# A change to a kernel

A Trainium2 kernel in Tile. Each change is traced through the code before it is run; then its result is given, and at the end why.

## The inputs

The reference program's inputs, by name, type and shape:

~~~text
x: float32 [16, 256, 28, 28]
L0_conv_centroids1: float32 [256, 16, 9]
L0_conv_wsub1: float32 [256, 9, 256]
L0_conv_bn1_gamma: float32 [256]
L0_conv_bn1_beta: float32 [256]
L0_conv_bn1_mean: float32 [256]
L0_conv_bn1_var: float32 [256]
L0_conv_centroids2: float32 [256, 16, 9]
L0_conv_wsub2: float32 [256, 9, 256]
L0_conv_bn2_gamma: float32 [256]
L0_conv_bn2_beta: float32 [256]
L0_conv_bn2_mean: float32 [256]
L0_conv_bn2_var: float32 [256]
L0_conv_se_w1: float32 [256, 16]
L0_conv_se_b1: float32 [16]
L0_conv_se_w2: float32 [16, 256]
L0_conv_se_b2: float32 [256]
~~~

## The kernel

This version passes the check below. Parts that the changes do not touch are left out, as marked.

~~~python
from contextlib import ExitStack
import concourse.bass as bass
import concourse.tile as tile
from concourse import mybir
from concourse.masks import make_block_diagonal
from concourse._compat import with_exitstack
F32 = mybir.dt.float32
I32 = mybir.dt.int32
U32 = mybir.dt.uint32
AF = mybir.ActivationFunctionType
ALU = mybir.AluOpType
AX = mybir.AxisListType
PSUM = bass.MemoryType.PSUM
DRAM = bass.MemoryType.DRAM
P = 128
H = W = 28
HW = H * W
PW = 30
NPAD = PW * PW
RT = 14
N = RT * W
PTW = RT * PW
K = 16
S = 9
NS = 9
NST = 18
GN_EPS = 1e-5
BN_EPS = 1e-5
SHIFT = 75.0
LIM = 1.0e36
CLIM = 64.0
MAPC = 7
HROW = NPAD - 1
NPT = 2
NQ = {"pair": 14, "one": 4}
KO = (8, 4, 5, 6, 7, 0, 1, 2, 3)
BLOCKS = ((0, 0), (0, 1), (1, 1), (1, 0))
SLOTS = {"A11": (0, 0), "A12": (1, 0), "S3": (0, 1), "A22": (1, 1), "S1": None, "S2": None, "S4": None}
PRODUCTS = {
    5: ("A11", 0, KO), 6: ("S1", 0, KO[:3]), 7: ("S1", 0, KO[3:]), 8: ("S3", 1, KO), 9: ("S2", 0, KO),
    10: ("S4", 2, KO), 11: ("A12", 3, KO), 12: ("A22", 0, KO),
}
LAST = {0: (12, 2.05), 1: (8, 2.05), 2: (10, 2.05), 3: (11, 2.9)}
def digits(h):
    g, j = h & 7, h >> 3
    return g >> 1, g & 1, j >> 2, j & 3
def tap_row(s):
    dy, dx = divmod(s, 3)
    return dy + (0, 8, 3)[dx]
BIAS_ROW = 11
def rows_of(m, c, a):
    r, c4, mm = c >> 1, 2 * (c & 1) + a, m & 3
    return r, c4, mm, 16 * r + 4 * mm + c4, 16 * (1 - r) + 4 * mm + c4
# ... lines 54 to 74 left out
):
    nc = tc.nc
    B, C, _ = x.shape
    NB = C // P
    RED = se_w1.shape[1]
    const = ctx.enter_context(tc.tile_pool(name="const", bufs=1))
    dram = ctx.enter_context(tc.tile_pool(name="dram", bufs=1, space=DRAM))
    small = ctx.enter_context(tc.tile_pool(name="small", bufs=2))
    p_ring = ctx.enter_context(tc.tile_pool(name="p_ring", bufs=4, space=PSUM))
    gmat = const.tile([P, P], F32, name="gmat")
    make_block_diagonal(nc, gmat, 8)
    ctx.enter_context(tc.manual_schedule())
    def banks(name):
        return p_ring.tile([P, 2, 512], F32, tag="ps", name=name)
    def bank(name):
        return banks(name)[:, 0, :]
    def view(t, off, dims):
        return bass.AP(t.tensor, t.offset + off, [list(d) for d in dims])
    home1 = [dram.tile([C, 2, HROW], F32, name=f"home1_{b}") for b in range(B)]
    home2 = [dram.tile([C, 2, HROW], F32, name=f"home2_{b}") for b in range(B)]
    home1.append(dram.tile([C, 2, HROW], F32, name="home1_x"))
    home2.append(dram.tile([C, 2, HROW], F32, name="home2_x"))
    d_wd = [dram.tile([P, 1024], F32, name=f"d_wd{l}") for l in range(2)]
    d_cwa = dram.tile([P, 1024], F32, name="d_cwa")
    d_cwb = dram.tile([P, 1024], F32, name="d_cwb")
    d_sk = dram.tile([C, S * K], F32, name="d_sk")
    d_ks = dram.tile([C, S * K], F32, name="d_ks")
    d_wa = dram.tile([2 * C, 4 * C], F32, name="d_wa")
    d_wb = dram.tile([C, C], F32, name="d_wb")
    d_ws = {n: dram.tile([P, NS, P], F32, name=f"d_w{n}") for n in ("S1", "S2", "S3", "S4")}
    d_sc = dram.tile([1, C], F32, name="d_sc")
    d_h0 = dram.tile([C, NPAD], F32, name="d_h0")
    nc.scalar.preload_act_table_set("natural_log_exp_and_others")
    io = ctx.enter_context(tc.tile_pool(name="io", bufs=1))
    wpool = ctx.enter_context(tc.tile_pool(name="wpool", bufs=1))
    epool = ctx.enter_context(tc.tile_pool(name="epool", bufs=6))
    rpool = ctx.enter_context(tc.tile_pool(name="rpool", bufs=2))
    xs = {}
    def load_x(b, spare=False):
        if spare:
            t = epool.tile([P, 4, N], F32, tag="e", name="e").rearrange("p i n -> p (i n)")
            t = t.rearrange("p (b n) -> p b n", b=NB)
        else:
            t = io.tile([P, NB, HW], F32, tag="xt", name="xt")
        nc.sync.dma_start(t, x[b].rearrange("(b p) n -> p b n", p=P))
        xs[b] = t
    def load_x0(k):
        if k == 0:
            xs[0] = io.tile([P, NB, HW], F32, tag="xt", name="xt")
        nc.sync.dma_start(xs[0][:, k], x[0, k * P : (k + 1) * P])
    load_x0(0)
    def load(ap, name, eng=None):
        t = const.tile(list(ap.shape), ap.dtype, name=name)
        (eng or nc.sync).dma_start(t, ap)
        return t
    wts = {}
    def load_wd(l, hh, eng=None):
        t = wpool.tile([P, 4, 4, 32], F32, tag=f"wd{hh}", name=f"wd{hh}")
        src = wd1 if l is None else d_wd[l]
        (eng or nc.sync).dma_start(t.rearrange("p a b c -> p (a b c)"), src[:, 512 * hh : 512 * hh + 512])
        wts["wd", hh] = t
    def load_cw(l, hh, eng=None):
        for n, src in (("cwa", cwa1 if l == 0 else d_cwa), ("cwb", cwb1 if l == 0 else d_cwb)):
            t = wpool.tile([P, 4, 4, 32], F32, tag=f"{n}{hh}", name=f"{n}{hh}")
            (eng or nc.sync).dma_start(t.rearrange("p a b c -> p (a b c)"), src[:, 512 * hh : 512 * hh + 512])
            wts[n, hh] = t
    wl = {n: wpool.tile([P, NS, P], F32, name=f"w_{n}") for n in SLOTS}
    def load_w(l, n, eng=None):
        hh, o = SLOTS[n]
        t = wl[n]
        eng = eng or nc.sync
        if l == 0:
            eng.dma_start(t, ws1[:, NS * hh : NS * hh + NS, o * P : (o + 1) * P])
        else:
            eng.dma_start(t[:, 0:8, :], view(d_wa, hh * 8 * P * C + o * P, [[C, P], [P * C, 8], [1, P]]))
            eng.dma_start(t[:, 8, :], d_wb[hh * P : hh * P + P, o * P : (o + 1) * P])
    def load_s(n):
        nc.sync.dma_start(wl[n], d_ws[n])
    def combine(n):
        a, b, op = {
            "S1": ("S3", "A22", ALU.add), "S2": ("S1", "A11", ALU.subtract),
            "S4": ("A12", "S2", ALU.subtract), "S3": ("A11", "S3", ALU.subtract),
        }[n]
        (nc.gpsimd if n in ("S2", "S4") else nc.vector).tensor_tensor(wl[n], wl[a], wl[b], op)
# ... lines 159 to 163 left out
    load_wd(None, 1)
    load_w(0, "A11")
    vecs = load(vec, "vecs", nc.gpsimd)
    w1_sb = const.tile([P, NB, 2 * RED], F32, name="w1_sb")
    w2_sb = const.tile([2 * RED, P], F32, name="w2_sb")
    b1_sb = const.tile([2 * RED, 1], F32, name="b1_sb")
    halves = const.tile([2 * RED, NB], F32, name="halves")
    nc.gpsimd.memset(halves, 0.0)
    nc.gpsimd.memset(halves[:RED, 0:1], 1.0)
    nc.gpsimd.tensor_scalar(halves[:, 1:2], halves[:, 0:1], -1.0, 1.0, op0=ALU.mult, op1=ALU.add)
    def load_se():
        for k in range(NB):
            nc.sync.dma_start(w1_sb[:, :, k * RED : (k + 1) * RED], se_w1.rearrange("(b p) r -> p b r", p=P))
            nc.sync.dma_start(w2_sb[k * RED : (k + 1) * RED], se_w2[:, k * P : (k + 1) * P])
            nc.sync.dma_start(b1_sb[k * RED : (k + 1) * RED], se_b1.rearrange("(p o) -> p o", o=1))
# ... lines 179 to 184 left out
    pts = [const.tile([P, 8, PTW], F32, name=f"pt{i}") for i in range(NPT)]
    hpads = [io.tile([P, NPAD], F32, tag="pc", name="hpad", bufs=4) for _ in range(NB)]
    xpads = [io.tile([P, NPAD], F32, tag="pc", name="xpad", bufs=4) for _ in range(NB)]
    qs = {
        "pair": [const.tile([P, 2, N], F32, name=f"qp{i}") for i in range(NQ["pair"])],
        "one": [const.tile([P, N], F32, name=f"qo{i}") for i in range(NQ["one"])],
    }
    nc.gpsimd.tensor_scalar(gmat, gmat, 1.0 / 8.0, None, op0=ALU.mult)
    mhalf = const.tile([P, NB], F32, name="mhalf")
    nc.gpsimd.memset(mhalf, -0.5)
    nc.vector.memset(xpads[0], 0.0)
    nc.gpsimd.memset(xpads[1], 0.0)
    def rsqrt(dst, src, eps, n):
        t = small.tile([P, n], F32, name="rs_t")
        nc.gpsimd.tensor_scalar(t, src, eps, None, op0=ALU.add)
        nc.gpsimd.tensor_tensor(dst, t, mhalf[:, :n], ALU.pow)
    nb2_sb = const.tile([P, NB], F32, name="nb2_sb")
    half_sum = const.tile([P, N], F32, name="half_sum")
    wsum = const.tile([P, 8 * B], F32, name="wsum")
    bn = []
    def setup_bn():
        nc.vector.tensor_scalar_mul(nb2_sb, vecs[:, :, 8], -1.0)
        for l in range(2):
            ga, be, mu, va = (vecs[:, :, 4 * l + i] for i in range(4))
            sc = const.tile([P, NB], F32, name=f"bnsc{l}")
            sh = const.tile([P, NB], F32, name=f"bnsh{l}")
            rsqrt(sc, va, BN_EPS, NB)
            nc.vector.tensor_mul(sc, sc, ga)
            nc.vector.tensor_mul(sh, mu, sc)
            nc.vector.tensor_sub(sh, be, sh)
            bn.append((sc, sh))
    cst = const.tile([P, 64], F32, name="cst")
    def center_sq(wf, c0, w, eng=None):
        sq = rpool.tile([P, N], F32, tag="r", name="sq")
        (eng or nc.vector).tensor_mul(sq[:, :w], wf[:, c0 : c0 + w], wf[:, c0 : c0 + w])
        return sq
    def center_add(wf, c0, w, sq):
        ps = bank("sqp")
        nc.tensor.matmul(ps[:, :w], lhsT=nhalf_sb, rhs=sq[:, :w], start=True, stop=True)
        nc.vector.tensor_add(wf[:, c0 : c0 + w], wf[:, c0 : c0 + w], ps[:, :w])
    def center_mean(wf, n, eng=None):
        g = wf.rearrange("p (g k) -> p g k", k=K)
        nc.vector.tensor_reduce(cst[:, : n // K], g, axis=AX.X, op=ALU.add)
        nc.vector.tensor_scalar_mul(cst[:, : n // K], cst[:, : n // K], 1.0 / K)
        (eng or nc.vector).tensor_sub(g, g, cst[:, : n // K].unsqueeze(2).to_broadcast([P, n // K, K]))
    def center(wf, n):
        for c0 in range(0, n, 256):
            center_add(wf, c0, 256, center_sq(wf, c0, 256))
        center_mean(wf, n)
    def keep_wd(hh):
        nc.gpsimd.dma_start(d_wd[0][:, 512 * hh : 512 * hh + 512], wts["wd", hh].rearrange("p a b c -> p (a b c)"))
    nrm = const.tile([P, B + 1, 3, NB], F32, name="nrm")
    gst = {}
    def gn_stats(b, k):
        if k == 0:
            gst[b] = (
                small.tile([P, NB, 2, 6], F32, name="gn_st"),
                small.tile([P, NB, 2], F32, name="gn_mv"),
            )
        st, mv = gst[b]
        for i in range(2):
            nc.vector.bn_stats(st[:, k, i, :], xs[b][:, k, i * (HW // 2) : (i + 1) * (HW // 2)])
        nc.vector.bn_aggr(mv[:, k, :], st[:, k])
    def gn_mean(b, k0=0, n=NB):
        st, mv = gst[b]
        ps = bank("gnp")[:, : 2 * n]
        nc.tensor.matmul(
            ps, lhsT=gmat, rhs=mv[:, k0 : k0 + n].rearrange("p b t -> p (b t)"), start=True, stop=True
        )
        gm = small.tile([P, NB, 2], F32, name="gn_gm")
        nc.vector.tensor_copy(gm[:, :n].rearrange("p b t -> p (b t)"), ps)
        dv = small.tile([P, NB], F32, name="gn_dv")
        nc.vector.tensor_sub(dv[:, :n], mv[:, k0 : k0 + n, 0], ps.rearrange("p (b t) -> p b t", t=2)[:, :, 0])
        nc.vector.tensor_mul(dv[:, :n], dv[:, :n], dv[:, :n])
        gst[b, "m"] = gm, dv
    def gn_var(b, k0=0, n=NB):
        gm, dv = gst.pop((b, "m"))
        ps = bank("gnp")[:, :n]
        nc.tensor.matmul(ps, lhsT=gmat, rhs=dv[:, :n], start=True, stop=True)
        var = small.tile([P, NB], F32, name="gn_var")
        nc.vector.tensor_add(var[:, :n], gm[:, :n, 1], ps)
        mean, rstd, shift = (nrm[:, b, i, k0 : k0 + n] for i in range(3))
        nc.vector.tensor_copy(mean, gm[:, :n, 0])
        rsqrt(rstd, var[:, :n], GN_EPS, n)
        nc.gpsimd.tensor_tensor(shift, mean, rstd, ALU.mult)
        nc.gpsimd.tensor_scalar(shift, shift, -1.0, None, op0=ALU.mult)
    def grid(t):
        return t.rearrange("p (r w) -> p r w", w=PW)
    def gn_apply(b, k):
        nc.scalar.activation(
            grid(xpads[k])[:, 1 : H + 1, 1 : W + 1], xs[b][:, k].rearrange("p (r w) -> p r w", w=W), AF.Identity,
            bias=nrm[:, b, 2, k : k + 1], scale=nrm[:, b, 1, k : k + 1],
        )
    def twice(t):
        return view(t, 0, [t.ap[0], [1, 2], [1, HROW]])
    def to_home1(b, k, half=None):
        if k == NB - 1:
            xs.pop(b)
        p0, p1 = (0, P) if half is None else (64 * half, 64 * half + 64)
        nc.sync.dma_start(home1[b][k * P + p0 : k * P + p1], twice(xpads[k][p0:p1]))
    def patches(u, p, single=None):
        hm = (home1 if u["l"] == 0 else home2)[u["b"]]
        at0 = ((u["hh"] * P + 8 * 8 * p) * 2) * HROW + RT * u["t"] * PW
        pt = u["pt", p]
        for dy in range(3):
            nc.sync.dma_start(
                pt[dy::8, :, : PTW - 2],
                view(hm, at0 + dy * PW, [[HROW, 16], [16 * HROW, 8], [1, PTW - 2]]),
            )
            (single or nc.sync).dma_start(
                pt[3 + dy :: 16, :, : PTW - 2],
                view(hm, at0 + dy * PW + 2, [[2 * HROW, 8], [16 * HROW, 8], [1, PTW - 2]]),
            )
    def logits(u, mm):
# ... lines 299 to 311 left out
    def exps(u, mm):
        eg = epool.tile([P, 4, N], F32, tag="e", name="e")
        for i, bk in enumerate(u.pop(("lg", mm))):
            nc.scalar.activation(eg[:, 2 * i : 2 * i + 2, :], bk[:, :, :N], AF.Exp, scale=2.0)
        u["e", mm] = eg
    def wide_copy(u, mm):
        eg = epool.tile([P, 4, N], F32, tag="e", name="e")
        for i, bk in enumerate(u.pop(("lg", mm))):
            nc.scalar.copy(eg[:, 2 * i : 2 * i + 2, :], bk[:, :, :N])
        u["e", mm] = eg
    def wide_turn(u, mm):
        z = io.tile([P, 4 * N], F32, tag="pb", name="z")
        nc.vector.transpose(z, u["e", mm].rearrange("p i n -> p (i n)"))
        mx = small.tile([P, N // 4], F32, name="mx", bufs=1)
        zk = z.rearrange("p (g k) -> p g k", k=K)
        nc.vector.tensor_reduce(mx, zk, axis=AX.X, op=ALU.max)
        u["z", mm] = z, mx
    def wide_sub(u, mm):
        z, mx = u["z", mm]
        zk = z.rearrange("p (g k) -> p g k", k=K)
        nc.gpsimd.tensor_tensor(zk, zk, mx.unsqueeze(2).to_broadcast([P, N // 4, K]), ALU.subtract)
    def wide_back(u, mm):
        z, _ = u.pop(("z", mm))
        nc.vector.transpose(u["e", mm].rearrange("p i n -> p (i n)"), z)
    def wide_exp(u, mm):
        eg = u["e", mm].rearrange("p i n -> p (i n)")
        nc.scalar.activation(eg, eg, AF.Exp, scale=2.0)
    def num_a(u, mm):
        bs = banks("na")
        es = u["e", mm]
        for i in range(4):
            for r in range(2):
                nc.tensor.matmul(
                    bs[32 * i : 32 * i + 32, r, :N],
                    lhsT=wts["cwa", u["hh"]][64 * r : 64 * r + 64, mm, i, :],
                    rhs=es[64 * r : 64 * r + 64, i, :],
                    start=True, stop=True,
                )
        u["na", mm] = bs
    def num_b(u):
        bs = banks("nb")
        for mm in range(4):
# ... lines 354 to 363 left out
    def split_b(u):
        b0 = u["nb"][:, 0]
        r = rpool.tile([P, N], F32, tag="r", name="r")
        nc.scalar.activation(r, b0[:, :N], AF.Identity, bias=zero, scale=m_hi)
        q = qs["one"][u["qi", 4]]
        nc.scalar.activation(q, b0[:, :N], AF.Identity, bias=zero, scale=m_lo)
        u["r"] = r
        u["q", 8] = q
    def join_b(u):
        b1 = u.pop("nb")[:, 1]
        r, q, w = u["r"], u["q", 8], u["w"]
        nc.vector.scalar_tensor_tensor(
            r, b1[:, :N], m_lo, r, op0=ALU.mult, op1=ALU.add, accum_out=wsum[:, w : w + 1]
        )
        nc.vector.scalar_tensor_tensor(q, b1[:, :N], m_hi, q, op0=ALU.mult, op1=ALU.add)
    def recip_dve(u):
        nc.vector.reciprocal(u["r"], u["r"])
    def mask_of(k):
        if k == 8:
            return [(xx + 16) % 32 for xx in range(32)]
        mm, r = divmod(k, 2)
        return [16 * (1 - r) + 4 * mm + (xx >> 3) for xx in range(32)]
    def spread(u, mm):
        if mm == 4:
            rb = rpool.tile([P, N], F32, tag="rb1", name="rb1", bufs=1)
            nc.vector.stream_shuffle(rb, u["r"], mask_of(8))
        else:
            rb = rpool.tile([P, 2, N], F32, tag="rb", name="rb", bufs=4)
            for r in range(2):
                nc.vector.stream_shuffle(rb[:, r, :], u["r"], mask_of(2 * mm + r))
        u["rb", mm] = rb
    def pair(u, mm):
        return qs["pair"][u["qi", mm]]
    def scale_q(u, mm):
        q = u["q", 8] if mm == 4 else pair(u, mm)
        nc.gpsimd.tensor_tensor(q, q, u.pop(("rb", mm)), ALU.mult)
    def copy_a(u, mm):
        for r in range(2):
            u["q", 2 * mm + r] = pair(u, mm)[:, r, :]
        nc.scalar.copy(pair(u, mm), u.pop(("na", mm))[:, :, :N])
    def scale_a(u, mm):
        rb = u.pop(("rb", mm))
        for r in range(2):
            u["q", 2 * mm + r] = pair(u, mm)[:, r, :]
        nc.vector.tensor_mul(pair(u, mm), u.pop(("na", mm))[:, :, :N], rb)
    accs = {}
    def product(key, us, w, ks, first=True, last=True):
        if first:
            accs[key] = bank("acc")
        for n, k in enumerate(ks):
            nc.tensor.matmul(
                accs[key][:, :N], lhsT=wl[w][:, k, :], rhs=us["q", k],
                start=first and n == 0, stop=last and n == len(ks) - 1,
            )
    def mix(out_u, mm, in0, in1):
        if mm == 4:
            nc.gpsimd.tensor_tensor(out_u["q", 8], in0["q", 8], in1["q", 8], ALU.subtract)
        else:
            nc.gpsimd.tensor_tensor(pair(out_u, mm), pair(in0, mm), pair(in1, mm), ALU.subtract)
    ys = {}
    def region(l, b, o, t):
        if l == 0:
            return grid(hpads[o])[:, 1 + RT * t : 1 + RT * t + RT, 1 : W + 1]
        if (b, o) not in ys:
            ys[b, o] = io.tile([P, HW], F32, tag="pc", name="y", bufs=4)
        return ys[b, o][:, N * t : N * t + N]
    def acc_of(l, key):
        a = accs[key][:, :N]
        return a.rearrange("p (r w) -> p r w", w=W) if l == 0 else a
    def half(l):
        return half_sum.rearrange("p (r w) -> p r w", w=W) if l == 0 else half_sum
    def place(l, b, o):
        return half(l) if o is None else region(l, b, *o)
    def acc_copy(l, b, dst, key):
        nc.scalar.copy(place(l, b, dst), acc_of(l, key))
        accs.pop(key)
    def acc_add(l, b, dst, key, other=(), op=ALU.add, pop=True):
        other = place(l, b, dst if other == () else other)
        if op == ALU.add:
            nc.vector.tensor_tensor(place(l, b, dst), acc_of(l, key), other, op)
        else:
            nc.vector.tensor_tensor(place(l, b, dst), other, acc_of(l, key), op)
        if pop:
            accs.pop(key)
    def reg_add(l, b, dst, a0, a1):
        nc.gpsimd.tensor_tensor(place(l, b, dst), place(l, b, a0), place(l, b, a1), ALU.add)
    def norm_out(l, b, o, t, src=None):
        sc, sh = bn[l]
# ... lines 452 to 455 left out
        else:
            if (b, "sum") not in ys:
                ys[b, "sum"] = small.tile([P, NB, 2], F32, name="ysum")
# ... lines 459 to 462 left out
    def norm_both(b, o):
        sc, sh = bn[1]
        if o == 0:
            ys[b, "sum"] = small.tile([P, NB, 2], F32, name="ysum")
        nc.scalar.activation(
            ys[b, o], ys[b, o], AF.Identity, bias=sh[:, o : o + 1], scale=sc[:, o : o + 1],
            accum_out=ys[b, "sum"][:, o, 0:1],
        )
    idx = {}
    def to_home2(b, o, r, src=None):
        nc.gpsimd.indirect_dma_start(
            out=home2[b].rearrange("c u n -> (c u) n"),
            out_offset=bass.IndirectOffsetOnAxis(ap=idx["col", o, 5 + r][:, 0:1], axis=0),
            in_=(hpads[o] if src is None else src)[:, r : r + HROW], in_offset=None,
        )
    score = const.tile([P, NB], F32, name="score")
    posn = const.tile([P, NB], F32, name="posn")
    csum = const.tile([P, NB], F32, name="csum")
    def code_load(o):
        c2 = io.tile([P, 1568], F32, tag="pb", name="c2")
        nc.sync.dma_start(c2[:, : S * K], sk2[o * P : (o + 1) * P, :])
        idx["c2"] = c2
    def code_spread(o):
        c2 = idx.pop("c2")
        mean = small.tile([P, S], F32, name="cmean")
        g = c2[:, : S * K].rearrange("p (s k) -> p s k", k=K)
        d = c2[:, 256 : 256 + S * K].rearrange("p (s k) -> p s k", k=K)
        nc.vector.tensor_reduce(csum[:, o : o + 1], c2[:, : S * K], axis=AX.X, op=ALU.max)
        nc.vector.tensor_scalar_mul(c2[:, 512 : 512 + S * K], c2[:, : S * K], -1.0)
        m2 = small.tile([P, 1], F32, name="cm2")
        nc.vector.tensor_reduce(m2, c2[:, 512 : 512 + S * K], axis=AX.X, op=ALU.max)
        nc.vector.tensor_max(csum[:, o : o + 1], csum[:, o : o + 1], m2)
        nc.vector.tensor_reduce(mean, g, axis=AX.X, op=ALU.add)
        nc.vector.tensor_scalar_mul(mean, mean, 1.0 / K)
        nc.vector.tensor_sub(d, g, mean.unsqueeze(2).to_broadcast([P, S, K]))
        nc.vector.tensor_scalar_max(c2[:, 256 : 256 + S * K], c2[:, 256 : 256 + S * K], 0.0)
        pk = small.tile([P, K], F32, name="pk")
        nc.vector.tensor_reduce(
            pk, c2[:, 256 : 256 + S * K].rearrange("p (s k) -> p k s", k=K), axis=AX.X, op=ALU.add
        )
        nc.vector.tensor_reduce(posn[:, o : o + 1], pk, axis=AX.X, op=ALU.max)
    def rank_score(o):
        nc.vector.tensor_reduce(score[:, o : o + 1], hpads[o], axis=AX.X, op=ALU.max)
        nc.vector.tensor_mul(score[:, o : o + 1], score[:, o : o + 1], posn[:, o : o + 1])
    def rank_keep(o):
        nc.sync.dma_start(view(d_sc, o * P, [[1, P], [1, 1]]), score[:, o : o + 1])
    def h0_keep(o):
        nc.sync.dma_start(d_h0[o * P : (o + 1) * P, :], hpads[o])
    def rank_row():
        row = io.tile([P, 1568], F32, tag="pb", name="row")
        nc.sync.dma_start(row[:, :C], view(d_sc, 0, [[0, P], [1, C]]))
        nc.sync.dma_start(row[:, C : 3 * C], before)
        idx["row"] = row
    def rank_make(o):
        row = idx["row"]
        eq, gt = row[:, 768:1024], row[:, 1024:1280]
        s = score[:, o : o + 1]
        nc.vector.scalar_tensor_tensor(
            eq, row[:, :C], s, row[:, C * (1 + o) : C * (2 + o)], op0=ALU.is_equal, op1=ALU.mult
        )
        nc.vector.scalar_tensor_tensor(gt, row[:, :C], s, eq, op0=ALU.is_gt, op1=ALU.add)
        rf = small.tile([P, 1], F32, name="rf")
        nc.vector.tensor_reduce(rf, gt, axis=AX.X, op=ALU.add)
        ri = small.tile([P, 1], U32, name="ri", bufs=2)
        nc.vector.tensor_copy(ri, rf)
        idx["rank", o] = ri
    def rank_look(o):
        t = const.tile([P, MAPC], U32, name=f"idx{o}")
        nc.gpsimd.indirect_dma_start(
            out=t, out_offset=None, in_=ids,
            in_offset=bass.IndirectOffsetOnAxis(ap=idx["rank", o][:, 0:1], axis=0),
        )
        idx[o] = t
    def rank_cols(o):
        for col in range(MAPC):
            c = const.tile([P, 1], U32, name=f"col{o}{col}")
            nc.gpsimd.tensor_copy(c, idx[o][:, col : col + 1])
            idx["col", o, col] = c
    def scatter(dst, col, o, src):
        nc.gpsimd.indirect_dma_start(
            out=dst, out_offset=bass.IndirectOffsetOnAxis(ap=idx["col", o, col][:, 0:1], axis=0),
            in_=src, in_offset=None,
        )
    pw = {}
    def stage():
        pw["st"] = io.tile([P, 1568], F32, tag="pb", name="st")
        return pw["st"]
    def h0_load(o):
        nc.sync.dma_start(stage()[:, :NPAD], d_h0[o * P : (o + 1) * P, :])
    def h0_put(o, r):
        to_home2(0, o, r, pw["st"])
    def codes_load(o):
        st = stage()
        nc.sync.dma_start(st[:, : S * K], sk2[o * P : (o + 1) * P, :])
        nc.sync.dma_start(st[:, 256 : 256 + S * K], ks2[o * P : (o + 1) * P, :])
    def codes_put(o, i):
        scatter((d_sk, d_ks)[i], i, o, pw["st"][:, 256 * i : 256 * i + S * K])
    def sub_load(o, part):
        n = 4 * C if part < 2 else C
        nc.sync.dma_start(stage()[:, :n], wsub2[o * P : (o + 1) * P, part * 4 * C : part * 4 * C + n])
    def sub_put(o, part):
        n = 4 * C if part < 2 else C
        scatter(d_wa if part < 2 else d_wb, 2 + part, o, pw["st"][:, :n])
    def prep_wd0():
        st = stage()
        nc.gpsimd.memset(st[:, :512], 0.0)
        for s in range(S):
            nc.sync.dma_start(
                st[tap_row(s) :: 16, :512].rearrange("p (a k) -> p a k", k=K),
                view(d_sk, s * K, [[S * K, 8], [8 * S * K, 32], [1, K]]),
            )
    def prep_wd1():
        st = pw["st"]
        f = st[:, 512:1536].rearrange("p (g a k) -> p g a k", a=2, k=K)
        for a in range(2):
            nc.vector.tensor_scalar(
                f[:, :, a, :], st[:, :512].rearrange("p (g k) -> p g k", k=K),
                m_wd[:, a : a + 1], None, op0=ALU.mult,
            )
    def prep_wd2(part):
        pw["sq"] = center_sq(pw["st"][:, 512:1536], 384 * part, min(384, 1024 - 384 * part), nc.gpsimd)
    def prep_wd3(part):
        center_add(pw["st"][:, 512:1536], 384 * part, min(384, 1024 - 384 * part), pw["sq"])
    def prep_wd4():
        st = pw.pop("st")
        center_mean(st[:, 512:1536], 1024, nc.gpsimd)
        f = st[:, 512:1536].rearrange("p (g n) -> p g n", n=32)
        nc.gpsimd.tensor_sub(f, f, kbias.unsqueeze(1).to_broadcast([P, 32, 32]))
        nc.sync.dma_start(d_wd[1], st[:, 512:1536])
    def prep_cw0():
        st = stage()
        for g in range(8):
            nc.sync.dma_start(
                st[16 * g : 16 * g + 16, : 32 * S].rearrange("p (g s) -> p g s", s=S),
                view(d_ks, g * 32 * S * K, [[S, K], [S * K, 32], [1, S]]),
            )
    def prep_cwa():
        st = pw["st"]
        src = st[:, : 32 * S].rearrange("p (g s) -> p g s", s=S)
        f = st[:, 512:1536].rearrange("p (g n) -> p g n", n=32)
        for c in range(4):
            nc.vector.tensor_scalar(f[:, :, 8 * c : 8 * c + 8], src[:, :, 0:8], m_cw[:, c : c + 1], None, op0=ALU.mult)
        nc.sync.dma_start(d_cwa, st[:, 512:1536])
    def prep_cwb(part):
        st = pw["st"]
        src = st[:, : 32 * S].rearrange("p (m i s) -> p m i s", i=4, s=S)
        f = st[:, 512:1536].rearrange("p (m i n) -> p m i n", i=4, n=32)
        for m in range(2 * part, 2 * part + 2):
            nc.gpsimd.tensor_copy(f[:, m], m_b[:, m % 4, :].unsqueeze(1).to_broadcast([P, 4, 32]))
            nc.gpsimd.tensor_mul(f[:, m], f[:, m], src[:, m, :, 8:9].to_broadcast([P, 4, 32]))
            nc.gpsimd.tensor_add(f[:, m], f[:, m], ones_b[:, m % 4, :].unsqueeze(1).to_broadcast([P, 4, 32]))
        if part == 3:
            pw.pop("st")
            nc.sync.dma_start(d_cwb, st[:, 512:1536])
    def sums_load(k0):
        st = stage()
        n = min(2, NS - k0)
        for hh in range(2):
            for o in range(2):
                at0 = 256 * (2 * hh + o)
                if n == 2:
                    nc.sync.dma_start(
                        st[:, at0 : at0 + 256].rearrange("p (s n) -> p s n", n=P),
                        view(d_wa, (hh * 8 + k0) * P * C + o * P, [[C, P], [P * C, 2], [1, P]]),
                    )
                else:
                    nc.sync.dma_start(st[:, at0 : at0 + P], d_wb[hh * P : hh * P + P, o * P : (o + 1) * P])
    def sums_put(k0):
        st = pw.pop("st")
        n = min(2, NS - k0)
        f = {w: st[:, 256 * i : 256 * i + P * n] for i, w in enumerate(("A11", "A21", "A12", "A22", "S1"))}
        for dst, a, b, op in (
            ("S1", "A21", "A22", ALU.add), ("A21", "A11", "A21", ALU.subtract),
            ("A22", "S1", "A11", ALU.subtract), ("A12", "A12", "A22", ALU.subtract),
        ):
            nc.gpsimd.tensor_tensor(f[dst], f[a], f[b], op)
        for n0, w in (("S1", "S1"), ("S3", "A21"), ("S2", "A22"), ("S4", "A12")):
            nc.sync.dma_start(d_ws[n0][:, k0 : k0 + n, :], f[w].rearrange("p (s n) -> p s n", n=P))
    se = {}
    def se_hidden(b):
        ysum = ys[b, "sum"]
        ps = bank("sep")[: 2 * RED, :1]
# ... lines 645 to 650 left out
        hid = small.tile([2 * RED, 1], F32, name="se_hid")
        nc.scalar.activation(hid, ps, AF.Relu, bias=b1_sb, scale=1.0 / HW)
        se[b] = small.tile([2 * RED, NB], F32, name="se_hh")
        nc.scalar.activation(se[b], halves, AF.Copy, scale=hid)
    def se_gate(b):
        ps = bank("sep")[:, :NB]
        nc.tensor.matmul(ps, lhsT=w2_sb, rhs=se[b], start=True, stop=True)
        gt = small.tile([P, NB], F32, name="se_gt")
        for k in range(NB):
            nc.scalar.activation(
                gt[:, k : k + 1], ps[:, k : k + 1], AF.Exp, bias=nb2_sb[:, k : k + 1], scale=-1.0
            )
        nc.vector.tensor_scalar_add(gt, gt, 1.0)
        nc.vector.reciprocal(gt, gt)
        se[b] = gt
    def finish_gate(b, k):
        y = ys[b, k]
        nc.scalar.activation(y, y, AF.Copy, scale=se[b][:, k : k + 1])
    def finish_norm(b, k):
        if k == 0:
            if b == B - 1:
                ys[b, "t"] = epool.tile([P, 4, N], F32, tag="e", name="xn").rearrange("p i n -> p (i n)")
            else:
                ys[b, "t"] = io.tile([P, 1568], F32, tag="pb", name="xn")
        nc.scalar.activation(
            ys[b, "t"][:, HW * k : HW * k + HW], xs[b][:, k], AF.Identity,
            bias=nrm[:, b, 2, k : k + 1], scale=nrm[:, b, 1, k : k + 1],
        )
    def finish_sum(b, k):
        nc.gpsimd.tensor_tensor(ys[b, k], ys[b, k], ys[b, "t"][:, HW * k : HW * k + HW], ALU.add)
        if k == NB - 1:
            ys.pop((b, "t"))
    def finish_relu(b, k):
        nc.scalar.activation(ys[b, k], ys[b, k], AF.Relu)
    def finish_add(b, k):
        nc.gpsimd.tensor_tensor(ys[b, k], ys[b, k], xs[b][:, k], ALU.add)
    def finish_fast(b, k):
        y = ys[b, k]
        t = ys[b, "t"][:, HW * k : HW * k + HW]
        nc.vector.scalar_tensor_tensor(y, y, se[b][:, k : k + 1], t, op0=ALU.mult, op1=ALU.add)
        if k == NB - 1:
            ys.pop((b, "t"))
        nc.vector.scalar_tensor_tensor(y, y, 0.0, xs[b][:, k], op0=ALU.max, op1=ALU.add)
    def store(b, k, dst=None, eng=None):
        (eng or nc.sync).dma_start(out[b, k * P : (k + 1) * P, :] if dst is None else dst, ys.pop((b, k)))
        if k == NB - 1:
            se.pop(b)
            xs.pop(b)
            ys.pop((b, "sum"))
    fl = const.tile([P, 4], F32, name="fl")
    fi = const.tile([1, 1], I32, name="fi")
    def flags():
        ok = epool.tile([P, 4, N], F32, tag="e", name="ok").rearrange("p i n -> p (i n)")
        ok = ok[:, : 16 * B].rearrange("p (a n) -> p a n", a=2)
        nc.vector.tensor_scalar(ok[:, 0], wsum, LIM, None, op0=ALU.is_le)
        nc.vector.tensor_scalar(ok[:, 1], wsum, 0.0, None, op0=ALU.is_ge)
        nc.vector.tensor_reduce(fl[:, 0:1], ok.rearrange("p a n -> p (a n)"), axis=AX.X, op=ALU.min)
        nc.vector.tensor_scalar(fl[:, 0:1], fl[:, 0:1], -1.0, 1.0, op0=ALU.mult, op1=ALU.add)
        nc.vector.tensor_reduce(fl[:, 2:3], csum, axis=AX.X, op=ALU.max)
        nc.vector.tensor_scalar(fl[:, 2:3], fl[:, 2:3], CLIM, None, op0=ALU.is_gt)
        nc.vector.tensor_add(fl[:, 0:1], fl[:, 0:1], fl[:, 2:3])
        nc.vector.memset(fl[:, 3:4], 1.0)
    def flag_sum():
        ps = bank("flp")[:, :1]
        nc.tensor.matmul(ps[0:1], lhsT=fl[:, 3:4], rhs=fl[:, 0:1], start=True, stop=True)
        nc.vector.tensor_copy(fi, ps[0:1])
    jobs = {}
    def at(cl, sub, f, *a, **kw):
        jobs.setdefault((cl, sub), []).append((f, a, kw))
    blocks = []
    for l in range(2):
        for b in range(B):
            for r, (hh, t) in enumerate(BLOCKS):
                blocks.append({"l": l, "b": b, "t": t, "hh": hh, "r": r})
    homes = []
    for j, u in enumerate(blocks):
        gi, g = 8 * (j // 4), 2 * j
        for mm in range(5):
            kind = "one" if mm == 4 else "pair"
            homes.append(((g + 3, 1.1) if 2 <= mm < 4 else (g + 2, 1.4), 1, j, mm, kind))
            homes.append(((gi + LAST[u["r"]][0], LAST[u["r"]][1]), 0, j, mm, kind))
    free = {kind: list(range(n)) for kind, n in NQ.items()}
    for _, alloc, j, mm, kind in sorted(homes):
        if alloc:
            blocks[j]["qi", mm] = free[kind].pop(0)
        else:
            free[kind].append(blocks[j]["qi", mm])
    for j, u in enumerate(blocks):
        g = 2 * j
        u["w"] = j
        wide = u["l"] == 1 and u["hh"] == 0
        for p in range(2):
            u["pt", p] = pts[p]
            at(g + p - NPT, 0.5, patches, u, p, nc.gpsimd if 0 < g + p < 5 else None)
            for q in range(2):
                mm = 2 * p + q
                at(g + p, 0.1 + 0.1 * q, logits, u, mm)
                if wide and mm == 0:
                    at(g, 0.12, wide_copy, u, mm)
                    at(g, 0.9, wide_turn, u, mm)
                    at(g, 0.95, wide_sub, u, mm)
                    at(g + 1, 0.3, wide_back, u, mm)
                    at(g + 1, 0.9, wide_exp, u, mm)
                else:
                    at(g + p, 0.12 + 0.1 * q, exps, u, mm)
        h = g + 2 if j else 1
        at(h, 1.3, num_b, u)
        at(h, 1.4, split_b, u)
        at(h, 1.5, join_b, u)
        at(h, 1.6, recip_dve, u)
        at(h, 1.7, spread, u, 4)
        at(h, 1.71, scale_q, u, 4)
        for mm in range(2):
            at(h, 1.35, num_a, u, mm)
            at(h, 1.45, copy_a, u, mm)
            at(h + 1, 1.8 + 0.01 * mm, spread, u, mm)
            at(h + 1, 1.8 + 0.01 * mm, scale_q, u, mm)
        for mm in range(2, 4):
            at(*((h, 1.8) if mm == 2 else (h + 1, 0.05)), spread, u, mm)
            at(h + 1, 1.0, num_a, u, mm)
            at(h + 1, 1.1, scale_a, u, mm)
    for l in range(2):
        for b in range(B):
            n = l * B + b
            g = 8 * n
            us = blocks[4 * n : 4 * n + 4]
            for c, (w, r, ks) in PRODUCTS.items():
                at(g + c - (c == 5 and n == 0), 2.0, product, (n, c), us[r], w, ks)
            for mm in (4, 2, 3, 0, 1):
                at(g + 5, 2.5, mix, us[0], mm, us[1], us[0])
                at(g + 7, 2.5 if mm < 2 else 1.75, mix, us[1], mm, us[2], us[1])
                at(*((g + 7, 2.6) if n < B - 1 else (g + 8, 1.0)), mix, us[0], mm, us[2], us[0])
                at(g + 10, 1.0, mix, us[0], mm, us[0], us[3])
            c11, c12, c21, c22 = (0, 0), (0, 1), (1, 0), (1, 1)
            at(g + (6 if n else 5), 0.0, acc_copy, l, b, c11, (n, 5))
            at(g + 7, 0.0, acc_copy, l, b, None, (n, 6))
            at(g + 8, 0.0, acc_add, l, b, None, (n, 7))
            at(g + 9, 0.0, acc_add, l, b, c21, (n, 8), c11)
            at(g + 10, 0.0, acc_add, l, b, c22, (n, 9), c11, pop=False)
            at(g + 10, 0.01, acc_add, l, b, c21, (n, 9))
            at(g + 10, 0.05, reg_add, l, b, c12, c22, None)
            at(g + 10, 0.06, reg_add, l, b, c22, c21, None)
            at(g + 11, 0.0, acc_add, l, b, c12, (n, 10))
            at(g + 12, 0.0, acc_add, l, b, c11, (n, 11))
            at(g + 13, 0.0, acc_add, l, b, c21, (n, 12), op=ALU.subtract)
            if l == 0 or b == B - 1:
                at(g + 11, 1.9, norm_out, l, b, *c12)
                at(g + 11, 1.91, norm_out, l, b, *c22)
                at(g + 12, 0.3, norm_out, l, b, *c11)
                at(g + 13, 0.3, norm_out, l, b, *c21)
            else:
                for o in range(NB):
                    at(g + 12 + o, 0.3, norm_both, b, o)
            if l == 0:
                for o in range(2):
                    if b == 0:
                        at(g + 12 + o, 0.35, rank_score, o)
                        at(g + 12 + o, 0.6, rank_keep, o)
                        at(g + 12 + 2 * o, 0.65, h0_keep, o)
                    else:
                        for r in range(2):
                            at(g + 12 + o + (o and r), (1.72, 2.9)[r] if o == 0 else (1.805, 2.9)[r], to_home2, b, o, r)
                if b + 1 < B:
                    at(*((g - 1, 2.6) if b else (3, 1.66)), load_x, b + 1)
                    for q in range(NB):
                        at(g + (1 + q if b else 5), 0.3, gn_stats, b + 1, q)
                    at(g + (3 if b else 5), 2.1, gn_mean, b + 1)
                    at(*((g + 4, 2.1) if b else (6, 0.25)), gn_var, b + 1)
                    for q in range(NB):
                        at(*((g + 5, 0.9) if b else (6, 0.3)), gn_apply, b + 1, q)
                        at(*((g + 5, 1.9) if b else (6, 0.4)), to_home1, b + 1, q)
            else:
                last = b == B - 1
                at(*((g + 11, 0.6) if last else (g + 13, 2.6)), load_x, b, last)
                at(g + 13, 2.1, se_hidden, b)
                at(g + 14, 1.05 if last else 2.1, se_gate, b)
                for q in range(NB):
                    at(*((g + 12, 0.4) if last else (g + 19, 0.9)), finish_norm, b, q)
                    if not last:
                        at(g + 19, 0.91, finish_gate, b, q)
                        at(g + 20, 0.05, finish_sum, b, q)
                        at(g + 20, 0.9, finish_relu, b, q)
                        at(g + 21, 0.05, finish_add, b, q)
                        at(g + 21, 0.06, store, b, q)
                    else:
                        at(g + 14, 1.92, finish_fast, b, q)
                        at(g + 14, 1.92, store, b, q)
                if b == B - 1:
                    at(g + 11, 0.65, flags)
                    at(g + 12, 2.9, flag_sum)
    at(4, 0.6, load_cw, 0, 1)
    at(3, 1.65, load_w, 0, "S3")
    at(3, 1.65, load_w, 0, "A22")
    at(6, 0.6, load_w, 0, "A12")
    for c, sub, m in ((5, 1.96, "S1"), (6, 1.96, "S3"), (7, 2.65, "S2"), (8, 1.96, "S4")):
        at(c, sub, combine, m)
    for hh in range(2):
        at(6, 2.7, keep_wd, hh)
    for o in range(2):
        at(8 + 2 * o, 0.6, code_load, o)
        at(9 + 2 * o, 1.9, code_spread, o)
    at(14, 0.7, rank_row)
    for o in range(2):
        at(15 + o, 1.9, rank_make, o)
        at(17, 1.805, rank_look, o)
    for o in range(2):
        at(18 + o, 2.7, rank_cols, o)
        at(20 + 2 * o, 0.6, h0_load, o)
        for r in range(2):
            at(*(((21, 1.77), (21, 1.808)), ((23, 2.7), (25, 1.78)))[o][r], h0_put, o, r)
        at(32 + 2 * o, 0.6, codes_load, o)
        for i in range(2):
            at(33 + 2 * o, 1.78 if o == i == 0 else 1.805, codes_put, o, i)
        for part in range(3):
            c = 36 + 6 * o + 2 * part
            at(c, 0.6, sub_load, o, part)
            at(c + 1, (1.77, 2.7, 1.78, 1.805)[(3 * o + part) % 4 if o == 0 else (3, 0, 1)[part]], sub_put, o, part)
    at(49, 0.6, prep_wd0)
    at(51, 0.3, prep_wd1)
    for part in range(3):
        at(51 + 2 * part, 1.9, prep_wd2, part)
        at(52 + 2 * part, 2.1, prep_wd3, part)
    at(59, 1.9, prep_wd4)
    at(60, 0.6, prep_cw0)
    at(61, 1.9, prep_cwa)
    for part in range(4):
        at((67, 68, 75, 76)[part], 2.3, prep_cwb, part)
    at(92, 2.3, load_se)
    for n in range(5):
        at(82 + 8 * n, 0.6, sums_load, 2 * n)
        at(83 + 8 * n, 2.3, sums_put, 2 * n)
    g = 8 * B
# ... lines 883 to 885 left out
    at(g + 2, 2.2, load_cw, 1, 1)
    at(g - 2, 2.2, load_w, 1, "A11")
    at(g, 0.6, load_s, "S1")
    at(g + 1, 0.6, load_s, "S3")
    at(g + 2, 0.6, load_s, "S2")
    at(g + 3, 0.6, load_s, "S4")
    at(g + 4, 0.6, load_w, 1, "A12")
    at(g + 5, 0.6, load_w, 1, "A22")
    def norm0(k):
        gn_stats(0, k)
        gn_mean(0, k, 1)
        gn_var(0, k, 1)
        gn_apply(0, k)
    def flat_wd(hh):
        return wts["wd", hh].rearrange("p a b c -> p (a b c)")
    squares = []
    def center_wd1(part):
        wf = flat_wd(1)
        if part == 0:
            squares.extend(center_sq(wf, c0, 256) for c0 in (0, 256))
        else:
            for c0 in (0, 256):
                center_add(wf, c0, 256, squares[c0 // 256])
            center_mean(wf, 512)
    nc.vector.memset(pts[0][:, :4], 1.0)
    nc.scalar.activation(
        pts[1], xpads[0][:, :PTW].unsqueeze(1).to_broadcast([P, 8, PTW]), AF.Identity, bias=1.0, scale=1.0
    )
    norm0(0)
    for i in range(2):
        to_home1(0, 0, i)
    nc.vector.memset(pts[0][:, 4:], 1.0)
    center(flat_wd(0), 512)
    norm0(1)
    at(-0.5, 0.7, to_home1, 0, 1)
    at(-0.4, 0.7, center_wd1, 0)
    at(1, 1.25, center_wd1, 1)
    at(1, 1.96, setup_bn)
    for t in hpads:
        at(1, 1.95, nc.gpsimd.memset, t, 0.0)
    for key in sorted(jobs):
        for f, a, kw in jobs[key]:
            f(*a, **kw)
    rv = nc.values_load(fi[0:1, 0:1], min_val=0, max_val=2 * P, skip_runtime_bounds_check_because="a sum of flags")
    with tc.If(rv > 0):
        with tc.For_i(0, B, 1) as it:
            t = io.tile([P, NB, HW], F32, tag="xt", name="xt")
            nc.gpsimd.dma_start(t, x[bass.ds(it, 1)].rearrange("o (b p) n -> p (o b) n", p=P))
            xs[B] = t
            hpads[:] = [io.tile([P, NPAD], F32, tag="pc", name="hpad", bufs=4) for _ in range(NB)]
            xpads[:] = [io.tile([P, NPAD], F32, tag="pc", name="xpad", bufs=4) for _ in range(NB)]
            for hp in hpads + xpads:
                nc.vector.memset(hp, 0.0)
            for k in range(NB):
                gn_stats(B, k)
            gn_mean(B)
            gn_var(B)
            for k in range(NB):
                gn_apply(B, k)
                nc.gpsimd.dma_start(home1[B][k * P : (k + 1) * P], twice(xpads[k]))
            for l in range(2):
                for hh in range(2):
                    load_wd(l, hh)
                    load_cw(l, hh)
                for n, at0 in SLOTS.items():
                    if at0:
                        load_w(l, n)
                for t2 in range(2):
                    us = []
                    for hh in range(2):
# ... lines 956 to 959 left out
                        for mm in range(4):
                            if mm % 2 == 0:
                                u["pt", mm // 2] = pts[mm // 2]
                                patches(u, mm // 2)
                            logits(u, mm)
                            wide_copy(u, mm)
# ... lines 966 to 972 left out
                        recip_dve(u)
                        spread(u, 4)
                        scale_q(u, 4)
                        for mm in range(4):
                            spread(u, mm)
                            num_a(u, mm)
                            scale_a(u, mm)
                    for o in range(2):
                        names = ("A11", "A12") if o == 0 else ("S3", "A22")
                        for hh in range(2):
                            product("g", us[hh], names[hh], range(NS), hh == 0, hh == 1)
                        norm_out(l, B, o, t2, acc_of(l, "g"))
                        accs.pop("g")
                if l == 0:
# ... lines 987 to 996 left out
_NAMES = ("L0_conv_centroids", "L0_conv_wsub")
# ... lines 998 to 1010 left out
    before = np.zeros((P, 2, ch), np.float32)
    for c0 in range(ch):
        i, a, m, c = digits(c0)
        r, c4, mm, rn, rs = rows_of(m, c, a)
# ... lines 1015 to 1056 left out
def kernel(**inputs):
# ... lines 1058 to 1063 left out
    args = [nc.dram_tensor(n, a.shape, _mybir.dt.from_np(a.dtype), kind="ExternalInput").ap() for n, a in arrays.items()]
    flat = arrays["in_x"].shape
    args.append(nc.dram_tensor("out_0_dram", flat, _mybir.dt.float32, kind="ExternalOutput").ap())
# ... lines 1067 to 1071 left out
~~~

## The check

Each version is built for the chip and then run in the instruction-level simulator with its race detector on. The run must end, and the outputs must be finite and agree with the reference within bounds. A version can fail by a data race, a semaphore race, a deadlock, NaN or inf, wrong values, a read of memory that it has not written, or a refusal by the build. The simulator fills memory that was never written with NaN and refuses most reads of bytes that still belong to an earlier tile. Tile gives a tile its slot at its first write; tiles of one tag take their slots in the order in which the code first writes them, while other ready work may be reordered; a deadlock over slots is found when the kernel is built. The race detector takes semaphore waits and drains, with what follows from them, as order. Queue order serves between TensorE's matmuls and transposes, except in the row-tile case below; on another engine it does not order a compute instruction's write after an earlier compute instruction's read, whatever the distance. It also counts as data races, when nothing orders them, two engines on one PSUM bank and 32-partition quadrant, reads included; two matmuls from different row tiles of one tiling mode into one bank and quadrant; and two Pool instructions in which different Q7 cores both read or both write the same 16 partitions, the cores being counted from each operand's start partition. A wait on an engine's compute instruction covers its earlier compute instructions. Most reads of SBUF or PSUM bytes last written under another tensor's name are refused, padding included.

## Change 1, to the kernel above

~~~diff
--- before.py
+++ after.py
@@ -255,7 +255,8 @@
         nc.vector.tensor_copy(gm[:, :n].rearrange("p b t -> p (b t)"), ps)
         dv = small.tile([P, NB], F32, name="gn_dv")
         nc.vector.tensor_sub(dv[:, :n], mv[:, k0 : k0 + n, 0], ps.rearrange("p (b t) -> p b t", t=2)[:, :, 0])
-        nc.vector.tensor_mul(dv[:, :n], dv[:, :n], dv[:, :n])
+        for i in range(n):
+            nc.vector.tensor_scalar_mul(dv[:, i : i + 1], dv[:, i : i + 1], dv[:, i : i + 1])
         gst[b, "m"] = gm, dv
     def gn_var(b, k0=0, n=NB):
         gm, dv = gst.pop((b, "m"))
@@ -491,7 +492,7 @@
         nc.vector.tensor_scalar_mul(c2[:, 512 : 512 + S * K], c2[:, : S * K], -1.0)
         m2 = small.tile([P, 1], F32, name="cm2")
         nc.vector.tensor_reduce(m2, c2[:, 512 : 512 + S * K], axis=AX.X, op=ALU.max)
-        nc.vector.tensor_max(csum[:, o : o + 1], csum[:, o : o + 1], m2)
+        nc.vector.tensor_scalar_max(csum[:, o : o + 1], csum[:, o : o + 1], m2[:, 0:1])
         nc.vector.tensor_reduce(mean, g, axis=AX.X, op=ALU.add)
         nc.vector.tensor_scalar_mul(mean, mean, 1.0 / K)
         nc.vector.tensor_sub(d, g, mean.unsqueeze(2).to_broadcast([P, S, K]))
@@ -503,9 +504,14 @@
         nc.vector.tensor_reduce(posn[:, o : o + 1], pk, axis=AX.X, op=ALU.max)
     def rank_score(o):
         nc.vector.tensor_reduce(score[:, o : o + 1], hpads[o], axis=AX.X, op=ALU.max)
-        nc.vector.tensor_mul(score[:, o : o + 1], score[:, o : o + 1], posn[:, o : o + 1])
+        nc.vector.tensor_scalar_mul(score[:, o : o + 1], score[:, o : o + 1], posn[:, o : o + 1])
+        wide = small.tile([P, 32], F32, name="score_w")
+        nc.vector.tensor_copy(wide, score[:, o : o + 1].to_broadcast([P, 32]))
+        turned = small.tile([P, 32], F32, name="score_t")
+        nc.vector.transpose(turned, wide)
+        idx["turned", o] = turned
     def rank_keep(o):
-        nc.sync.dma_start(view(d_sc, o * P, [[1, P], [1, 1]]), score[:, o : o + 1])
+        nc.sync.dma_start(view(d_sc, o * P, [[32, 4], [1, 32]]), idx["turned", o][::32, :])
     def h0_keep(o):
         nc.sync.dma_start(d_h0[o * P : (o + 1) * P, :], hpads[o])
     def rank_row():
@@ -515,12 +521,14 @@
         idx["row"] = row
     def rank_make(o):
         row = idx["row"]
-        eq, gt = row[:, 768:1024], row[:, 1024:1280]
+        eq, gt = row[:, 768:1024], (row[:, 1024:1280] if o else row[:, 1280:1536])
         s = score[:, o : o + 1]
-        nc.vector.scalar_tensor_tensor(
-            eq, row[:, :C], s, row[:, C * (1 + o) : C * (2 + o)], op0=ALU.is_equal, op1=ALU.mult
-        )
-        nc.vector.scalar_tensor_tensor(gt, row[:, :C], s, eq, op0=ALU.is_gt, op1=ALU.add)
+        nc.vector.tensor_scalar(eq, row[:, :C], s, None, op0=ALU.is_equal)
+        nc.vector.tensor_scalar(gt, row[:, :C], s, None, op0=ALU.is_gt)
+        nc.gpsimd.tensor_tensor(eq, eq, row[:, C * (1 + o) : C * (2 + o)], ALU.mult)
+        nc.gpsimd.tensor_tensor(gt, gt, eq, ALU.add)
+    def rank_sum(o):
+        gt = idx["row"][:, 1024:1280] if o else idx["row"][:, 1280:1536]
         rf = small.tile([P, 1], F32, name="rf")
         nc.vector.tensor_reduce(rf, gt, axis=AX.X, op=ALU.add)
         ri = small.tile([P, 1], U32, name="ri", bufs=2)
@@ -741,7 +749,7 @@
         wide = u["l"] == 1 and u["hh"] == 0
         for p in range(2):
             u["pt", p] = pts[p]
-            at(g + p - NPT, 0.5, patches, u, p, nc.gpsimd if 0 < g + p < 5 else None)
+            at(g + p - NPT, 0.5, patches, u, p, nc.gpsimd if g + p == 1 else None)
             for q in range(2):
                 mm = 2 * p + q
                 at(g + p, 0.1 + 0.1 * q, logits, u, mm)
@@ -761,10 +769,15 @@
         at(h, 1.7, spread, u, 4)
         at(h, 1.71, scale_q, u, 4)
         for mm in range(2):
-            at(h, 1.35, num_a, u, mm)
-            at(h, 1.45, copy_a, u, mm)
-            at(h + 1, 1.8 + 0.01 * mm, spread, u, mm)
-            at(h + 1, 1.8 + 0.01 * mm, scale_q, u, mm)
+            if j < 2:
+                at(h + 1, 0.06, spread, u, mm)
+                at(h + 1, 1.01, num_a, u, mm)
+                at(h + 1, 1.11, scale_a, u, mm)
+            else:
+                at(h, 1.35, num_a, u, mm)
+                at(h, 1.45, copy_a, u, mm)
+                at(h + 1, 1.8 + 0.01 * mm, spread, u, mm)
+                at(h + 1, 1.8 + 0.01 * mm, scale_q, u, mm)
         for mm in range(2, 4):
             at(*((h, 1.8) if mm == 2 else (h + 1, 0.05)), spread, u, mm)
             at(h + 1, 1.0, num_a, u, mm)
@@ -796,17 +809,17 @@
             if l == 0 or b == B - 1:
                 at(g + 11, 1.9, norm_out, l, b, *c12)
                 at(g + 11, 1.91, norm_out, l, b, *c22)
-                at(g + 12, 0.3, norm_out, l, b, *c11)
+                at(g + 12, 1.46, norm_out, l, b, *c11)
                 at(g + 13, 0.3, norm_out, l, b, *c21)
             else:
                 for o in range(NB):
-                    at(g + 12 + o, 0.3, norm_both, b, o)
+                    at(g + 12 + o, 0.3 if o else 1.46, norm_both, b, o)
             if l == 0:
                 for o in range(2):
                     if b == 0:
-                        at(g + 12 + o, 0.35, rank_score, o)
-                        at(g + 12 + o, 0.6, rank_keep, o)
-                        at(g + 12 + 2 * o, 0.65, h0_keep, o)
+                        at(g + 12 + o, 0.35 if o else 1.91, rank_score, o)
+                        at(g + 12 + o, 0.6 if o else 1.92, rank_keep, o)
+                        at(g + 12 + 2 * o, 0.65 if o else 1.93, h0_keep, o)
                     else:
                         for r in range(2):
                             at(g + 12 + o + (o and r), (1.72, 2.9)[r] if o == 0 else (1.805, 2.9)[r], to_home2, b, o, r)
@@ -829,7 +842,7 @@
                     if not last:
                         at(g + 19, 0.91, finish_gate, b, q)
                         at(g + 20, 0.05, finish_sum, b, q)
-                        at(g + 20, 0.9, finish_relu, b, q)
+                        at(g + 20, 1.46, finish_relu, b, q)
                         at(g + 21, 0.05, finish_add, b, q)
                         at(g + 21, 0.06, store, b, q)
                     else:
@@ -839,8 +852,8 @@
                     at(g + 11, 0.65, flags)
                     at(g + 12, 2.9, flag_sum)
     at(4, 0.6, load_cw, 0, 1)
-    at(3, 1.65, load_w, 0, "S3")
-    at(3, 1.65, load_w, 0, "A22")
+    at(2, 1.65, load_w, 0, "S3")
+    at(2, 1.65, load_w, 0, "A22")
     at(6, 0.6, load_w, 0, "A12")
     for c, sub, m in ((5, 1.96, "S1"), (6, 1.96, "S3"), (7, 2.65, "S2"), (8, 1.96, "S4")):
         at(c, sub, combine, m)
@@ -852,6 +865,7 @@
     at(14, 0.7, rank_row)
     for o in range(2):
         at(15 + o, 1.9, rank_make, o)
+        at(16 + o, 1.7, rank_sum, o)
         at(17, 1.805, rank_look, o)
     for o in range(2):
         at(18 + o, 2.7, rank_cols, o)
@@ -920,9 +934,9 @@
     at(-0.5, 0.7, to_home1, 0, 1)
     at(-0.4, 0.7, center_wd1, 0)
     at(1, 1.25, center_wd1, 1)
-    at(1, 1.96, setup_bn)
+    at(-0.45, 0.7, setup_bn)
     for t in hpads:
-        at(1, 1.95, nc.gpsimd.memset, t, 0.0)
+        at(-0.45, 0.8, nc.gpsimd.memset, t, 0.0)
     for key in sorted(jobs):
         for f, a, kw in jobs[key]:
             f(*a, **kw)
~~~

### Trace

1. The diff, hunk by hunk.
 - `gn_mean`: the square of `dv` becomes one `tensor_scalar_mul` per column.
 - `code_spread`: `tensor_max` becomes `tensor_scalar_max` with `m2[:, 0:1]`.
 - `rank_score`/`rank_keep`: new `small` tiles `score_w` and `score_t` [128, 32], a vector transpose, and a store of 4 x 32 into `d_sc`.
 - `rank_make`/`rank_sum`: compares on Vector, mult and add on Pool, `gt` at columns 1280:1536 for o=0, and the reduction split off.
 - `patches`: Pool queue only for `g + p == 1`.
 - `num_a` of mm 0 and 1 for `j < 2`: moved from (h, 1.35) to (h+1, 1.01), with `scale_a` at (h+1, 1.11) in place of `copy_a`. Tags `ps`, `e` and `rb`.
 - `norm_out`/`norm_both` of c11 moved to 1.46; `rank_score(0)`, `rank_keep(0)`, `h0_keep(0)` moved to 1.91 to 1.93; `finish_relu` to 1.46.
 - Loads of `S3` and `A22` moved to (2, 1.65); `rank_sum` scheduled; `setup_bn` and the `hpads` memsets moved to -0.45.

2. `gn_mean`: is a column legal as its own scalar? It is a [P, 1] fp32 operand in SBUF, starting at partition 0 like the input. With n=1 only column 0 runs, with n=2 both; each is dv*dv. The value is unchanged, and Tile tracks the read after write. `m2[:, 0:1]` is likewise a [P, 1] fp32 scalar, written by the `tensor_reduce` just above. Both close.

3. `rank_score`: `wide[p, j] = score[p]`. The Trainium skill (VectorE: DVE Perf Modes) states that the DVE transpose works on 32x32 blocks, so `turned[32q, j] = wide[32q + j, 0] = score[32q + j]`. `idx["turned", o][::32, :]` picks partitions 0, 32, 64, 96, and the destination `[[32, 4], [1, 32]]` from `o * P` puts score[32q + j] at o*128 + 32q + j. That is the old layout. Partitions are stepped by dim 0 only. Each new tag is used twice in a pool of 2 buffers, so no slot wait arises.

4. `rank_make`: `row` is 1568 wide; columns 0:256 and 256:768 come from DMA, eq is 768:1024, and the two `gt` ranges are disjoint and end at 1536. Order: `rank_make(0)` (15, 1.9), `rank_sum(0)` (16, 1.7), `rank_make(1)` (16, 1.9), `rank_sum(1)` (17, 1.7), `rank_look` (17, 1.805). eq is rewritten for o=1 after the o=0 add in code order, and Tile adds the wait across engines. The next `pb` tile is `h0_load(0)` at (20, 0.6). is_equal times mask, plus is_gt, gives the old sum. Closed.

5. Moved norms: for b=0, c11 is normed at (12, 1.46), read by `rank_score(0)` at 1.91 and kept at 1.93; hpads[0] is next written by `acc_copy` at (14, 0.0). For b>0, `to_home2(b, 0, 0)` comes at (g+12, 1.72), after 1.46. `norm_both(b, 0)` at (g+12, 1.46) still precedes o=1 at (g+13, 0.3), so `ysum` exists. The body of `norm_out` is partly left out and is not relied on.

6. Setup: `vecs` is loaded before `setup_bn` in code, and the memsets at -0.45 come before the first `region` write at (5, 0.0). `load_w` of S3 and A22 into their fixed tiles at (2, 1.65) precedes `combine` at 5. The queue choice in `patches` changes no address.

7. The moved `num_a`. Take j=0: g=0, h=1. `exps` fill e0, e1 at (0, 0.12) and (0, 0.22), and e2, e3 at cycle 1. `num_b` reads at (1, 1.3). All four are now released by `num_a` at (2, 1.0) and (2, 1.01). Meanwhile j=1 (g=2) fills e0', e1' at (2, 0.12) and (2, 0.22). Live: 4 + 2 = 6, and `epool` has `bufs=6`. It just fits.
 In the `ps` ring at (2, 1.0) the four `na` tiles take 4 slots of 4. `nb` was finished by `join_b` at (1, 1.5) and no product is open before (4, 2.0). This fits too.

8. Now j=1: g=2 and `h = g + 2 if j else 1` gives h=4, not g+1. Its `e` tiles are written at cycles 2 (e0', e1') and 3 (e2', e3'). `num_b` reads them at (4, 1.3), and the last readers are `at(h + 1, 1.0, num_a, ...)` for mm 2, 3 and `at(h + 1, 1.01, num_a, u, mm)` for mm 0, 1, at cycle 5. All four therefore stay live until (5, 1.0).
 j=2 has g=4: `exps` at (4, 0.12) and (4, 0.22) take two more slots, making 6. At (5, 0.12), `exps(u2, 2)` asks for a seventh `e` tile, and at (5, 0.22) an eighth.
 Count for the passing code: mm 0 and 1 of j=1 were released at (4, 1.35), leaving e2', e3' + 2 + 2 = 6 at cycle 5. The old figure agrees with `bufs=6`; the new one is 8.

9. Can the seventh request be met by moving `num_a` of j=1 ahead? Those matmuls first write `na` tiles of tag `ps`, and tiles of one tag are first written in code order. Before them in code come `logits(u2, 2)` at (5, 0.1) and `logits(u2, 3)` at (5, 0.2). `exps` shows what each holds: `for i, bk in enumerate(u.pop(("lg", mm)))` writes `eg[:, 2 * i : 2 * i + 2, :]` of a 4-wide tile, hence two ring tiles per logits. The body of `logits` is partly left out, but this reader fixes the count.
 Two logits take 2 + 2 = 4 slots, the whole of `bufs=4`. They are released only by `exps(u2, 2)` and `exps(u2, 3)`.
 So `exps(u2, 2)` needs an `e` slot; the oldest holders are e0' to e3', each of which needs its `num_a` at (5, 1.0) or (5, 1.01); `num_a` needs a `ps` slot; that needs `exps(u2, 2)`. e0'' and e1'' are no way out, since their `num_b` comes at (6, 1.3).

10. Could another holder of `e` have freed a slot? The other users of tag `e` are the spare `load_x`, `xn` and `ok`, all in the last image, and `wide_copy` runs only in layer 1 and the fallback. j=0's four tiles were released in cycle 2 and are already discounted. The ring is full from three earlier pairs of live tiles, so the cycle stands under either a fixed order or a reordering.

11. `rb` for j=1: mm 2 at (4, 1.8), mm 3 at (5, 0.05), mm 0 and 1 at (5, 0.06): four tiles of `bufs=4`, released by `scale_a` at (5, 1.1) and (5, 1.11). That holds by itself.

12. The arithmetic hunks close. The delayed `num_a` of block j=1 leaves eight `e` tiles needed in six slots, with the release behind the PSUM ring that those same `exps` must empty. This is certain on every schedule and is met when slots are assigned. The forecast is a deadlock, found by the build.

Verdict before the run: it deadlocks (chance of passing: 4 in 100).

### Result

The version deadlocked.

~~~text
DeadlockException: Deadlock detected!
Tile e_738 (needed by I-739, InstActivation from kernel.py::316) is waiting for a slot of tag 'e' (without tag= or offset=, a tile's tag is its name) of pool 'epool' (bufs=6); all of that tag's slots are held by e_481, e_502, e_571, e_592, e_621, e_642.
Tile na_776 (needed by I-777, InstMatmult from kernel.py::345) is waiting for a slot of tag 'ps' of pool 'p_ring' (bufs=4); all of that tag's slots are held by lg_720, lg_729, lg_741, lg_750.
If the tiles on a line above must be live at the same time, raise bufs= for their tag or give some of them another tag.
  line 1081, in kernel: with _tile.TileContext(nc) as tc:
~~~

## Trying a fix

Steps 8 and 9 found this. `e_738` is the seventh request; `e_481`, `e_502`, `e_571`, `e_592` are block 1's, `e_621`, `e_642` block 2's. `na_776` waits behind four `lg` slots. Block 1 must release mm 0 and 1 in cycle 4; block 0 can keep the delay.

~~~diff
--- before.py
+++ after.py
@@ -770,5 +770,5 @@
         at(h, 1.71, scale_q, u, 4)
         for mm in range(2):
-            if j < 2:
+            if j == 0:
                 at(h + 1, 0.06, spread, u, mm)
                 at(h + 1, 1.01, num_a, u, mm)
~~~

Block 1 again runs `num_a` at (4, 1.35), so cycle 5 needs six `e` tiles of six. Block 0 keeps the new path: four `e` tiles plus two of block 1 fill the pool in cycle 2, its four `na` tiles fill the ring, and its four `rb` tiles fill `bufs=4`. No slot is spare there, but each is released without a circle. The remaining risk is a fault in the moved setup, norm or ranking hunks that the build's stop hid; their order reads sound. Chance of passing: 85 in 100.

The patched version passed the check.

The run confirms that restoring block 1's old timing removes the deadlock; the patched version was not run on a chip. It cures the fault. It gives up the delayed `num_a` with `scale_a` for mm 0 and 1 of block 1, which return to `copy_a` and `scale_q`. "Block 1 must release mm 0 and 1 in cycle 4" is too strict. By the printed lists, one of these two `num_a` calls ahead of the `logits` call at (5, 0.2) would open the circle: two ring slots are then still free, and the `e` slot it releases lets `exps` at (5, 0.12) run and empty two more. No run shown tries this. The other hunks passed only together.

## Why change 1 failed

The deciding rule is the check's: tiles of one tag are first written in the order of the code. A `num_a` placed after the `logits` calls of cycle 5 therefore cannot take its `ps` slot ahead of them, although it is the reader that frees `e` slots. Before the change, `at(h, 1.35, num_a, u, mm)` protected these lines: it freed two of block 1's `e` tiles in cycle 4, so the peak stayed at six.

On a chip. The build stops while the instructions are being ordered, so no program exists and nothing reaches a chip.

The trace in hindsight. Steps 8 and 9 decided it, and they hold. Step 9 concerned `logits`, whose body is partly left out, and took its two ring tiles from the printed reader in `exps`; the holders in the message settle that count. Step 7's fit for j=0 is supported by the patched version, which keeps 1.01 and 1.11 for that block.

To carry over. When a scheduled read that frees ring slots is moved later, recount the live tiles of that tag for each block the new condition covers, including one whose start cycle differs, and check that the read's own output slot does not depend on the work now waiting.
